# Deeper buffering of gathered expert rows and of output rows in the expert phase, using spare SBUF regions

A Trainium2 kernel in raw Bass, reviewed for correctness before it was run.

## The reference

~~~python
import numpy as np
import jax
import jax.numpy as jnp
def _softmax(x, axis=-1):
    return jax.nn.softmax(x, axis=axis)
def _gelu(x):
    return jax.nn.gelu(x, approximate=True)
def _silu(x):
    return jax.nn.silu(x)
def _sigmoid(x):
    return jax.nn.sigmoid(x)
def _layernorm(x, axis=-1, eps=1e-05):
    m = jnp.mean(x, axis=axis, keepdims=True)
    v = jnp.var(x, axis=axis, keepdims=True)
    return (x - m) / jnp.sqrt(v + eps)
def _scatter_add(tgt, idx, src, axis=0):
    return tgt.at[idx].add(src)
def _segment_sum(src, seg, n):
    return jax.ops.segment_sum(src, seg, n)
kernel_name = 'mk_xattn_ffn_d1_seqx_r4_fd9c96'
def setup_inputs(seed: int=0):
    np.random.seed(seed)
    _w = jnp.asarray
    def _rec_inputs():
        import jax
        import jax.numpy as jnp
        _rk = jax.random.key(seed)
        x = -0.0005207 + 1.001 * jax.random.normal(jax.random.fold_in(_rk, 1), (4, 512, 512), jnp.float32)
        _lenS = 512 - jax.random.randint(jax.random.fold_in(_rk, 7), (4,), 0, max(1, 512 // 4) + 1, jnp.int32)
        _lenS2 = 512 - jax.random.randint(jax.random.fold_in(_rk, 8), (4,), 0, max(1, 512 // 4) + 1, jnp.int32)
        _ctx_2048P = jax.random.normal(jax.random.fold_in(_rk, 12), (4, 16, 512), jnp.float32)
        _ctx_2048c = jax.random.dirichlet(jax.random.fold_in(_rk, 512), 0.3 * jnp.ones((16,), jnp.float32), (4, 512))
        _ctx_2048t = jnp.einsum('bsk,bkd->bsd', _ctx_2048c, _ctx_2048P)
        _ctx_2048t = _ctx_2048t * jax.lax.rsqrt(jnp.mean(jnp.square(_ctx_2048t)) + 1e-12) * 0.953939
        ctx_2048 = -5.72187e-05 + 0.999849 * (_ctx_2048t + 0.3 * jax.random.normal(jax.random.fold_in(_rk, 612), (4, 512, 512), jnp.float32))
        _validS = jnp.arange(512)[None, :] < _lenS[:, None]
        _validS2 = jnp.arange(512)[None, :] < _lenS2[:, None]
        _causal = jnp.tril(jnp.ones((512, 512), dtype=bool))
        mask_BxSx4224_bf0 = jnp.logical_not(jnp.ones((4, 512, 1056), dtype=bool))
        return (x, ctx_2048, mask_BxSx4224_bf0)
    x, ctx_2048, mask_BxSx4224_bf0 = _rec_inputs()
    def _L0_xattn_setup():
        import jax, jax.numpy as jnp
        import numpy as np
        import math
        DIM = 512
        B, Q_LEN, KV_LEN = (8, 128, 1024)
        key = jax.random.key(seed)
        ks = jax.random.split(key, 8)
        x = jax.random.normal(ks[0], (B, Q_LEN, DIM), dtype=jnp.float32)
        mask = jnp.zeros((B, Q_LEN, KV_LEN + Q_LEN), dtype=bool)
        k_cache = jax.random.normal(ks[1], (B, KV_LEN, DIM), dtype=jnp.float32)
        v_cache = jax.random.normal(ks[2], (B, KV_LEN, DIM), dtype=jnp.float32)
        scale = 1.0 / math.sqrt(DIM)
        wq = jax.random.normal(ks[3], (DIM, DIM), dtype=jnp.float32) * scale
        wk = jax.random.normal(ks[4], (DIM, DIM), dtype=jnp.float32) * scale
        wv = jax.random.normal(ks[5], (DIM, DIM), dtype=jnp.float32) * scale
        wo = jax.random.normal(ks[6], (DIM, DIM), dtype=jnp.float32) * scale
        return {'x': x, 'mask': mask, 'k_cache': k_cache, 'v_cache': v_cache, 'wq': wq, 'wk': wk, 'wv': wv, 'wo': wo}
    _L0_xattn_all = _L0_xattn_setup()
    _L0_xattn_in = {k: v for k, v in _L0_xattn_all.items() if k in ('wq', 'wk', 'wv', 'wo')}
    del _L0_xattn_all
    def _L0_ffn_setup():
        import jax, jax.numpy as jnp
        import numpy as np
        E = 64
        K = 6
        CAP = 128
        SCALE = 1.0
        H = 512
        I = 192
        SI = I * 2
        B, S = (2, 256)
        def _moe(x, gate_w, gate_up_proj, down_proj, shared_gate_w, shared_up_w, shared_down_w):
            b, s, h = x.shape
            T = b * s
            xf = x.reshape(T, h)
            scores = jax.nn.softmax(xf @ gate_w.T, axis=-1)
            topk_w, topk_idx = jax.lax.top_k(scores, K)
            topk_w = topk_w * SCALE
            flat_e = topk_idx.reshape(-1)
            order = jnp.argsort(flat_e)
            sorted_e = flat_e[order]
            sorted_tok = (order // K).astype(jnp.int32)
            sorted_w = topk_w.reshape(-1)[order]
            counts = jnp.zeros((E,), jnp.int32).at[flat_e].add(1)
            offsets = jnp.cumsum(counts) - counts
            pos = jnp.arange(T * K, dtype=jnp.int32) - offsets[sorted_e]
            buf_tok = jnp.full((E, CAP), T, jnp.int32).at[sorted_e, pos].set(sorted_tok, mode='drop')
            buf_w = jnp.zeros((E, CAP), x.dtype).at[sorted_e, pos].set(sorted_w, mode='drop')
            xp = jnp.concatenate([xf, jnp.zeros((1, h), x.dtype)], axis=0)
            gx = xp[buf_tok]
            gu = jnp.einsum('ech,ehi->eci', gx, gate_up_proj)
            g, u = jnp.split(gu, 2, axis=-1)
            hid = jax.nn.silu(g) * u
            eo = jnp.einsum('eci,eih->ech', hid, down_proj) * buf_w[..., None]
            routed = jnp.zeros((T + 1, h), x.dtype).at[buf_tok.reshape(-1)].add(eo.reshape(-1, h))[:T]
            shared = jax.nn.silu(xf @ shared_gate_w.T) * (xf @ shared_up_w.T) @ shared_down_w.T
            return (routed + shared).reshape(b, s, h)
        key = jax.random.key(seed)
        ks = jax.random.split(key, 7)
        x = jax.random.normal(ks[0], (B, S, H), jnp.float32)
        gate_w = jax.random.normal(ks[1], (E, H), jnp.float32) * 0.02
        gate_up_proj = jax.random.normal(ks[2], (E, H, 2 * I), jnp.float32) * 0.02
        down_proj = jax.random.normal(ks[3], (E, I, H), jnp.float32) * 0.02
        shared_gate_w = jax.random.normal(ks[4], (SI, H), jnp.float32) * 0.02
        shared_up_w = jax.random.normal(ks[5], (SI, H), jnp.float32) * 0.02
        shared_down_w = jax.random.normal(ks[6], (H, SI), jnp.float32) * 0.02
        return dict(x=x, gate_w=gate_w, gate_up_proj=gate_up_proj, down_proj=down_proj, shared_gate_w=shared_gate_w, shared_up_w=shared_up_w, shared_down_w=shared_down_w)
    _L0_ffn_all = _L0_ffn_setup()
    _L0_ffn_in = {k: v for k, v in _L0_ffn_all.items() if k in ('gate_w', 'gate_up_proj', 'down_proj', 'shared_gate_w', 'shared_up_w', 'shared_down_w')}
    del _L0_ffn_all
    return {'x': x, 'ctx_2048': ctx_2048, 'mask_BxSx4224_bf0': mask_BxSx4224_bf0, 'L0_xattn_wq': _L0_xattn_in['wq'], 'L0_xattn_wk': _L0_xattn_in['wk'], 'L0_xattn_wv': _L0_xattn_in['wv'], 'L0_xattn_wo': _L0_xattn_in['wo'], 'L0_ffn_gate_w': _L0_ffn_in['gate_w'], 'L0_ffn_gate_up_proj': _L0_ffn_in['gate_up_proj'], 'L0_ffn_down_proj': _L0_ffn_in['down_proj'], 'L0_ffn_shared_gate_w': _L0_ffn_in['shared_gate_w'], 'L0_ffn_shared_up_w': _L0_ffn_in['shared_up_w'], 'L0_ffn_shared_down_w': _L0_ffn_in['shared_down_w']}
def reference(x, ctx_2048, mask_BxSx4224_bf0, L0_xattn_wq, L0_xattn_wk, L0_xattn_wv, L0_xattn_wo, L0_ffn_gate_w, L0_ffn_gate_up_proj, L0_ffn_down_proj, L0_ffn_shared_gate_w, L0_ffn_shared_up_w, L0_ffn_shared_down_w):
    import jax
    import jax.numpy as jnp
    def _L0_xattn_ref(x, mask, k_cache, v_cache, wq, wk, wv, wo):
        import jax, jax.numpy as jnp
        import numpy as np
        import math
        DIM = 512
        B, Q_LEN, KV_LEN = (8, 128, 1024)
        q = jnp.einsum('bsd,ed->bse', x, wq)
        k_new = jnp.einsum('bsd,ed->bse', x, wk)
        v_new = jnp.einsum('bsd,ed->bse', x, wv)
        k = jnp.concatenate([k_cache, k_new], axis=1)
        v = jnp.concatenate([v_cache, v_new], axis=1)
        scale = 1.0 / math.sqrt(q.shape[-1])
        scores = jnp.einsum('bqd,bkd->bqk', q, k) * scale
        attn = jax.nn.softmax(scores, axis=-1)
        out = jnp.einsum('bqk,bkd->bqd', attn, v)
        return jnp.einsum('bqd,ed->bqe', out, wo)
    def _L0_ffn_ref(x, gate_w, gate_up_proj, down_proj, shared_gate_w, shared_up_w, shared_down_w):
        import jax, jax.numpy as jnp
        import numpy as np
        E = 64
        K = 6
        CAP = 128
        SCALE = 1.0
        H = 512
        I = 192
        SI = I * 2
        B, S = (2, 256)
        def _moe(x, gate_w, gate_up_proj, down_proj, shared_gate_w, shared_up_w, shared_down_w):
            b, s, h = x.shape
            T = b * s
            xf = x.reshape(T, h)
            scores = jax.nn.softmax(xf @ gate_w.T, axis=-1)
            topk_w, topk_idx = jax.lax.top_k(scores, K)
            topk_w = topk_w * SCALE
            flat_e = topk_idx.reshape(-1)
            order = jnp.argsort(flat_e)
            sorted_e = flat_e[order]
            sorted_tok = (order // K).astype(jnp.int32)
            sorted_w = topk_w.reshape(-1)[order]
            counts = jnp.zeros((E,), jnp.int32).at[flat_e].add(1)
            offsets = jnp.cumsum(counts) - counts
            pos = jnp.arange(T * K, dtype=jnp.int32) - offsets[sorted_e]
            buf_tok = jnp.full((E, CAP), T, jnp.int32).at[sorted_e, pos].set(sorted_tok, mode='drop')
            buf_w = jnp.zeros((E, CAP), x.dtype).at[sorted_e, pos].set(sorted_w, mode='drop')
            xp = jnp.concatenate([xf, jnp.zeros((1, h), x.dtype)], axis=0)
            gx = xp[buf_tok]
            gu = jnp.einsum('ech,ehi->eci', gx, gate_up_proj)
            g, u = jnp.split(gu, 2, axis=-1)
            hid = jax.nn.silu(g) * u
            eo = jnp.einsum('eci,eih->ech', hid, down_proj) * buf_w[..., None]
            routed = jnp.zeros((T + 1, h), x.dtype).at[buf_tok.reshape(-1)].add(eo.reshape(-1, h))[:T]
            shared = jax.nn.silu(xf @ shared_gate_w.T) * (xf @ shared_up_w.T) @ shared_down_w.T
            return (routed + shared).reshape(b, s, h)
        return _moe(x, gate_w, gate_up_proj, down_proj, shared_gate_w, shared_up_w, shared_down_w)
    x = x + _L0_xattn_ref(_layernorm(x, axis=-1), mask_BxSx4224_bf0, ctx_2048, ctx_2048, L0_xattn_wq, L0_xattn_wk, L0_xattn_wv, L0_xattn_wo)
    x = x + _L0_ffn_ref(_layernorm(x, axis=-1), L0_ffn_gate_w, L0_ffn_gate_up_proj, L0_ffn_down_proj, L0_ffn_shared_gate_w, L0_ffn_shared_up_w, L0_ffn_shared_down_w)
    return x
_drawn_inputs = setup_inputs
def setup_inputs(seed=0):
    import zlib
    import numpy as np
    out = dict(_drawn_inputs(seed))
    spreads = {}
    factors = {'L0_ffn_gate_w': 8.0,
     'L0_ffn_gate_up_proj': 8.0,
     'L0_ffn_down_proj': 8.0,
     'L0_ffn_shared_gate_w': 8.0,
     'L0_ffn_shared_up_w': 8.0,
     'L0_ffn_shared_down_w': 8.0}
    for name, (base, spread) in spreads.items():
        noise = np.random.default_rng([zlib.crc32(name.encode()), seed]).standard_normal(out[name].shape)
        drawn = base * np.exp(spread * noise) if base else spread * noise
        out[name] = jnp.asarray(drawn.astype(out[name].dtype))
    for name, factor in factors.items():
        out[name] = (out[name] * factor).astype(out[name].dtype)
    return out
~~~

## The kernel before

This version passed the check below.

Parts that the change does not touch are left out, as marked.

~~~python
from contextlib import ExitStack
import numpy as np
import concourse.bass as bass
from concourse import mybir
F32 = mybir.dt.float32
F32R = mybir.dt.float32r
BF16 = mybir.dt.bfloat16
I32 = mybir.dt.int32
U32 = mybir.dt.uint32
ALU = mybir.AluOpType
ACT = mybir.ActivationFunctionType
AX = mybir.AxisListType
P = 128
B, S, D = 4, 512, 512
T = B * S
C = D // P
NT = S // P
KV = 2 * S
E, K, CAP = 64, 6, 128
I = 192
SI = 2 * I
EPS = 1e-5
SCALE = float(D) ** -0.5
ROWS = T + CAP
OVER = float(1 << 20)
BANKS = 4
FIRST = [("xnT", i) for i in range(NT)] + [("q", m) for m in range(C)] + [("k", m) for m in range(C)] + [("v", 0)]
# ... lines 28 to 37 left out
GROUPS = {"first": FIRST, True: groups_of(True), False: groups_of(False)}
PER = len(GROUPS[True])
assert PER % BANKS == 0
AT = {key: {name: n for n, name in enumerate(groups)} for key, groups in GROUPS.items()}
SPLIT = {key: [g for g in groups if g[0] in ("xnT", "q", "k", "v", "pT", "av", "x2T")]
         for key, groups in GROUPS.items()}
SPLIT_AT = {key: {name: n for n, name in enumerate(groups)} for key, groups in SPLIT.items()}
FIRST_ITEMS = ["wq'", "wk'", "gate", "ctxT'", "wv'"]
ITEMS = ["ctx", "wo", "ctxT'", "wq'", "wk'", "wv'"]
LAST_ITEMS = ["ctx", "wo", "sg", "su", "sd"]
POINTS = 4 + 3 + 2 * C
AT_ONCE = 4
WSLOT = {"wq'": 0, "wk'": 1, "wv'": 0, "wo": 1}
# ... lines 51 to 56 left out
def item_index(key, name):
    if key == "first":
        return FIRST_ITEMS.index(name)
    return len(FIRST_ITEMS) + (ITEMS if key else LAST_ITEMS).index(name)
def item_place(b, key, name):
    return item_index(key, name) + (0 if key == "first" else b * len(ITEMS))
def attention_and_router(nc, ctx, sem, t, table, x2_rows, second_sum, x2T_kept, kept):
    def sb(name, shape, dt=F32):
        return ctx.enter_context(nc.sbuf_tensor(name, shape, dt))
    def pair(name, shape):
        return sb(name + "_hi", shape, F32R), sb(name + "_lo", shape, F32R)
    ident, slot, rows, own = kept.ident, kept.slot, kept.rows, kept.own
    stage = sb("stage", [P, 2, C * D])
    w = pair("w", [P, 2, C * D])
# ... lines 71 to 137 left out
    bank = ctx.enter_context(nc.psum_tensor("bank", [P, BANKS, 512], F32))
    scores = ctx.enter_context(nc.psum_tensor("scores", [P, 2, KV], F32))
# ... lines 140 to 188 left out
    out_v = t["out"][0:T, :].rearrange("(b i p) d -> b i p d", b=B, p=P)
    x2_v = x2_rows[0:T, :].rearrange("(b i p) d -> b i p d", b=B, p=P)
    ctx_v = t["ctx"].rearrange("(b i p) d -> b p i d", b=B, p=P)
    weight_source = {"wq'": t["wqT"], "wk'": t["wkT"], "wv'": t["wvT"], "wo": t["woT"],
# ... lines 193 to 226 left out
    def sync(sp, before_last_rows):
        def load_item(b, key, name, source_batch=None):
            n = item_place(b, key, name)
            sp.wait_ge(item_low, n + 1)
# ... lines 231 to 280 left out
        sp.dma_start(table.rearrange("(s e) b -> s (e b)", s=CAP), pad_rows).then_inc(pads_stored, 16)
        sp.dma_start(x2_rows[T:ROWS, :], zero_rows).then_inc(pads_stored, 16)
        sp.dma_start(t["out"][T:ROWS, :], zero_rows).then_inc(pads_stored, 16)
        sp.wait_ge(pads_stored, 48)
        zeros = x2_rows[T:ROWS, :]
        sp.dma_start(second_sum[0:T, :].rearrange("(n p) d -> n p d", p=P),
                     zeros.unsqueeze(0).to_broadcast([T // P, P, D])).then_inc(kept.sum_cleared, 16)
# ... lines 288 to 291 left out
    def gpsimd(pool):
# ... lines 293 to 299 left out
        pool.iota(own[:, :], [[P, T // P]], base=0, channel_multiplier=1,
                  allow_small_or_imprecise_dtypes=True)
        link(pool.memset(ident[:, :], 0.0))
        pads = pbuf[:, 0, 0:2 * E].rearrange("p (e b) -> p e b", b=2)
        link(pool.iota(pads[:, :, 0], [[0, E]], base=T, channel_multiplier=1,
                       allow_small_or_imprecise_dtypes=True))
        pool.nop().then_inc(const_ready, 1)
        pool.affine_select(out=ident[:, :], in_=ident[:, :], compare_op=ALU.not_equal, fill=1.0,
                           base=0, pattern=[[-1, P]], channel_multiplier=1)
        pool.memset(half[:, :], -0.5)
# ... lines 310 to 324 left out
        def body(b, more):
# ... lines 326 to 334 left out
            for i in range(NT):
# ... lines 336 to 339 left out
                for k in range(K):
                    turn = i * K + k - AT_ONCE
                    if turn >= 0:
                        pool.wait_ge(paced, (b + 1) * POINTS + turn * POINTS // (NT * K - AT_ONCE) + 1)
                    pool.indirect_dma_start(
                        out=table, out_offset=bass.IndirectOffsetOnAxis(ap=slot[:, i, k:k + 1], axis=0),
                        in_=rows[:, i, k, :], in_offset=None, bounds_check=E * CAP - 1,
                        oob_is_err=False).then_inc(scattered, 16)
            pool.wait_ge(scattered, (b + 1) * 16 * NT * K)
# ... lines 349 to 469 left out
    def vector(dve, two):
# ... lines 471 to 485 left out
        def layernorm_stats(by_tile=False):
# ... lines 487 to 493 left out
            link(last)
            dve.tensor_scalar(veps[:, :], mv[:, :, 1], EPS, None, ALU.add).then_inc(var_ready, 1)
        def layernorm_apply():
            for i in range(NT):
                dve.tensor_scalar(xn[:, i, :], xn[:, i, :], mv[:, i, 0:1], rstd[:, i:i + 1],
                                  ALU.subtract, ALU.mult).then_inc(xn_ready, 1)
        def maximum(b, i):
            dve.wait_ge(scores_full, b * NT + i + 1)
            link(dve.reduce_max(mx[:, i:i + 1], scores[:, i % 2, :], AX.X))
            dve.tensor_scalar(negmax[:, i:i + 1], mx[:, i:i + 1], -SCALE, None,
                              ALU.mult).then_inc(negmax_ready, 1)
        def last_routes(b, after):
            products = kept.products
            tmp = products[0][:, 0:3 * E].rearrange("p (a e) -> p a e", e=E)
            two.dve_hid(dve, 0)
            two.dve_weights(dve, 0, 1)
            two.dve_low(dve, 0)
            low_logits = products[3][:, 0:2 * E].rearrange("p (i e) -> p i e", e=E)
            for n in range(2):
                tiles = (2 * n, 2 * n + 1)
# ... lines 514 to 520 left out
            link(last)
            dve.tensor_scalar(negtop[:, :], top8[:, :, 0], -1.0, None, ALU.mult).then_inc(negtop_ready, 1)
            for i in range(NT):
                last = dve.max_index(arg8[:, i, :], top8[:, i, :], logits[:, i, :])
# ... lines 525 to 531 left out
            hot_of = hot.rearrange("p (i k) e -> p i k e", k=K)
            third = [products[k][:, 0:NT * E].rearrange("p (i e) -> p i e", e=E) for k in range(3)]
            for k in range(3):
                last = dve.tensor_tensor(third[k], hot_of[:, :, 2 * k, :], hot_of[:, :, 2 * k + 1, :], ALU.add)
# ... lines 536 to 541 left out
            for i in range(NT):
                last = dve.tensor_tensor(products[i][:, 0:K * E].rearrange("p (k e) -> p k e", e=E), hot_of[:, i, :, :],
                                         pos[:, i, :].unsqueeze(1).to_broadcast([P, K, E]), ALU.mult)
            link(last)
            dve.nop().then_inc(group_taken, 1)
            for i in range(NT):
                last = dve.tensor_reduce(posk[:, i, :], products[i][:, 0:K * E]
                                         .rearrange("p (k e) -> p k e", e=E), AX.X, ALU.add)
            link(last)
# ... lines 551 to 557 left out
            after(("tab", 0))
            added = bank_of(False, ("tab", 0))[:, 0:E]
            dve.scalar_tensor_tensor(out=tmp[:, 0, :], in0=added, scalar=0.0,
                                     in1=own[:, 0:1].to_broadcast([P, E]), op0=ALU.not_equal, op1=ALU.mult)
            link(dve.tensor_tensor(tmp[:, 1, :], added, kept.tab[:, :, 0], ALU.add))
            link(dve.tensor_tensor(kept.idx_all[:, 0:E], tmp[:, 1, :], tmp[:, 0, :], ALU.subtract))
            dve.nop().then_inc(group_taken, 1)
# ... lines 565 to 588 left out
        def body(b, more):
# ... lines 590 to 619 left out
            else:
                low_item(b, more, "su")
                dve.tensor_scalar(value, tok[:, :], -float(T), None, ALU.add)
            l(("av", 2), ("av", 3))
            if more:
# ... lines 625 to 631 left out
            for i in range(NT):
# ... lines 633 to 639 left out
                link(dve.bn_aggr(mv2[:, i, :], stats2[:, i, :]))
                dve.tensor_scalar(veps2[:, i:i + 1], mv2[:, i, 1:2], EPS, None,
                                  ALU.add).then_inc(var_ready, 1)
                if i:
# ... lines 644 to 669 left out
            link(last)
            dve.tensor_scalar(negtop[:, :], top8[:, :, 0], -1.0, None, ALU.mult).then_inc(negtop_ready, 1)
            for i in range(NT):
                last = dve.max_index(arg8[:, i, :], top8[:, i, :], logits[:, i, :])
# ... lines 674 to 718 left out
            dve.tensor_copy(earlier[:, 0, :], earlier[:, NT, :])
            link(dve.tensor_scalar(tok[:, :], tok[:, :], float(S), None, ALU.add))
        dve.nop().then_inc(group_taken, BANKS)
        dve.nop().then_inc(item_low, 2)
# ... lines 723 to 743 left out
    def tensor(pe, two):
        def cols(n, width=P):
            return slice(n * width, (n + 1) * width)
        ALL = slice(None)
        def project(b, key, *groups, pace=False):
            for group in groups:
# ... lines 750 to 752 left out
                if kind == "v":
                    terms = [(at(xnT, ALL, c, cols(m)), at(wt, ALL, c, ALL)) for c in range(C)]
                else:
                    terms = [(at(wt, ALL, c, cols(m)), at(xnT, ALL, c, ALL)) for c in range(C)]
                chain(key, group, terms, pace)
        def at(operand, *index):
            return tuple(h[index] for h in operand)
        def claim(b, key, group):
            pe.wait_ge(group_taken, place(b, key, group) + 1)
# ... lines 762 to 771 left out
        def transposes(b, key, group, source):
            claim(b, key, group)
            for j in range(4):
                last = pe.transpose(bank_of(key, group)[:, cols(j)], source[:, cols(j)], ident[:, :])
            last.then_inc(group_full, 1)
        def scores_of(b, i, new_keys=None):
            if i >= 2:
                pe.wait_ge(exp_done, b * NT + i - 1)
            for half_, keys in ((0, ctxT), (1, kT)):
                if half_ and new_keys:
                    new_keys()
                for c in range(C):
                    last = product(pe, scores[:, i % 2, cols(half_, S)], at(qT, ALL, c, cols(i)),
                                   at(keys, ALL, c, ALL), c == 0, c == C - 1)
                    if i >= 2 and c == C - 2:
                        last.then_inc(paced, 1)
            last.then_inc(scores_full, 1)
        def last_routes(b):
            two.pe_up(pe, 0)
            for n in range(2):
                claim(b, False, ("logits", n))
                for i in (2 * n, 2 * n + 1):
                    taken(b, False, ("x2T", i))
                    for c in range(C):
                        sides = gate[:, c, :, :].rearrange("p h e -> p (h e)")
                        out = bank_of(False, ("logits", n))[:, cols(i % 2, 2 * E)]
                        pe.matmul(out, x2T[0][:, c, cols(i)], sides, start=c == 0, stop=False)
                        last = pe.matmul(out, x2T[1][:, c, cols(i)], sides, start=False, stop=c == C - 1)
                last.then_inc(group_full, 1)
            two.pe_gate(pe, 1)
# ... lines 802 to 804 left out
            for i in range(NT):
                pos = bank_of(False, ("pos", 0))[:, cols(i, E)]
                pe.matmul(pos, ones[:, :], earlier[:, 0, :], start=True, stop=False)
                for o in range(i):
# ... lines 809 to 833 left out
        def body(b, more):
            def pT_of(i):
                pe.wait_ge(exp_done, b * NT + i + 1)
                for n in (2 * i, 2 * i + 1):
                    transposes(b, more, ("pT", n), pbuf[:, i % 2, cols(n % 2, 512)])
            def next_xnT(*tiles):
                for i in tiles:
# ... lines 841 to 852 left out
            for m in range(C):
                claim(b, more, ("av", m))
                for c in range(2 * C):
                    if m == 0 and c == C:
                        taken(b, more, ("v", C - 1))
                    last = product(pe, bank_of(more, ("av", m)), at(cx if c < C else v, ALL, c % C, cols(m)),
                                   at(pT, ALL, c, ALL), c == 0, c == 2 * C - 1)
                    if c % C == C - 2:
# ... lines 861 to 868 left out
            for i in range(NT):
                claim(b, more, ("wo", i))
                for c in range(C):
                    if i == 0:
                        taken(b, more, ("av", c))
                    last = product(pe, bank_of(more, ("wo", i)), at(qT, ALL, c, cols(i)),
                                   at(wo, ALL, c, ALL), c == 0, c == C - 1)
                last.then_inc(group_full, 1)
# ... lines 877 to 908 left out
            for i in range(NT):
                if i % 2 == 0:
                    pe.wait_ge(chosen_ready, b + 1)
                    claim(b, more, ("pos", i // 2))
                pos = bank_of(more, ("pos", i // 2))[:, cols(i % 2, E)]
                pe.matmul(pos, before[:, :], chosen_b[:, i, :], start=True, stop=False)
                last = pe.matmul(pos, ones[:, :], earlier[:, i, :], start=False, stop=True)
# ... lines 916 to 920 left out
        for n in range(24):
            pe.transpose(scores[:, 0, cols(n % 4)], ident[:, :], ident[:, :])
        for i in range(NT):
            pe.wait_ge(xn_ready, i + 1)
# ... lines 925 to 928 left out
        for turn, (still, moving) in enumerate(((wq[0], xnT[0]), (wq[0], xnT[1]), (wq[1], xnT[0]))):
# ... lines 930 to 933 left out
            for m in range(C):
                if turn == 0:
                    claim(0, "first", ("q", m))
                for c in range(C):
                    last = pe.matmul(bank_of("first", ("q", m)), still[:, c, cols(m)], moving[:, c, :],
                                     start=turn == 0 and c == 0, stop=turn == 2 and c == C - 1)
                if turn == 2:
                    last.then_inc(group_full, 1)
        item(0, "first", "wk'")
        project(0, "first", *[("k", m) for m in range(C)])
        item(0, "first", "wv'")
        project(0, "first", ("v", 0))
        taken(0, "first", ("q", C - 1))
        item(0, "first", "ctxT'")
        scores_of(0, 0, lambda: taken(0, "first", ("k", C - 1)))
        scores_of(0, 1)
        for b in range(B - 1):
            body(b, True)
        body(B - 1, False)
    return Programs(sync, gpsimd, scalar, vector, tensor)
def product(pe, out, still, moving, first, last):
    pe.matmul(out, still[0], moving[0], start=first, stop=False)
    pe.matmul(out, still[0], moving[1], start=False, stop=False)
    return pe.matmul(out, still[1], moving[0], start=False, stop=last)
GU = C * 2 * I
HP = 2 * P
ROW = GU + D
RAW = 4
GU_SLOTS = 2
DN_SLOTS = 3
EO = 4
PAIRS = [(b, m) for b in (0, B - 1, *range(1, B - 1)) for m in range(3)]
LEAD_PAIRS = 4
LEAD_TILES = 2
TILES_OF = {b: [(b, i) for i in range(NT)] for b in range(B)}
def shared_events(batches):
    order, tiles = [], list(TILES_OF[0][LEAD_TILES:])
    for b in batches:
        halves = [(side, n) for n, pair in enumerate(PAIRS) if pair[0] == b and n >= LEAD_PAIRS
                  for side in ("gate", "up")]
        while tiles:
            order += [halves.pop(0), ("down", tiles.pop(0))]
        order += halves
        tiles = list(TILES_OF[b])
    return order + [("down", tile) for tile in tiles]
LAST = B - 2
STAGE_EVENTS = shared_events((B - 1, *range(1, LAST)))
TAIL_EVENTS = [(side, n) for n, pair in enumerate(PAIRS) if pair[0] == LAST for side in ("gate", "up")] + \
    [("down", tile) for tile in TILES_OF[LAST]]
EVENTS = STAGE_EVENTS + TAIL_EVENTS
EVENT_AT, BEGUN_AT = {}, {}
for _k, _event in enumerate(STAGE_EVENTS):
    EVENT_AT[3 * _k + (_event[0] != "down")] = _event
    if _event[0] != "down":
        BEGUN_AT[3 * _k] = _event
assert max(EVENT_AT) < E - 4
for _k, _event in enumerate(TAIL_EVENTS[:2]):
    BEGUN_AT[E - 4 + 2 * _k], EVENT_AT[E - 3 + 2 * _k] = _event, _event
for _k, _event in enumerate(TAIL_EVENTS[2:]):
    EVENT_AT[E + _k] = _event
STEPS = max(EVENT_AT) + 2
SPLITS = {}
_at = 0
for _n in range(LEAD_PAIRS - 1, len(PAIRS)):
    _before = PAIRS[(_n // 3 - 1) * 3][0]
    _at = max(_at + 1, EVENTS.index(("down", TILES_OF[_before][-1])))
    if ("up", _n) in EVENTS:
        _at = max(_at, EVENTS.index(("up", _n)))
    SPLITS[EVENTS[_at]] = _n
EVENT_STEP = {event: step for step, event in EVENT_AT.items()}
SETS = [("shared", tile) for tile in TILES_OF[0][:LEAD_TILES]]
for _e in range(E):
    SETS.append(("expert", _e))
    if _e in EVENT_AT and EVENT_AT[_e][0] == "down":
        SETS.append(("shared", EVENT_AT[_e][1]))
CHAINED = len(SETS)
SETS += [("shared", tile) for tile in TILES_OF[LAST]]
SET_NO = {what: r for r, what in enumerate(SETS)}
assert len(SETS) == E + T // P and len(SETS) % 2 == 0
PIECES = [("gu", 0, 0), ("gu", 0, 1), ("gu", 1, 0), ("gu", 1, 1), ("dn", 0, 0), ("gu", 2, 0), ("gu", 2, 1),
          ("dn", 1, 0), ("dn", 2, 0)]
LEAD = len(PIECES)
for _e in range(3, E):
    PIECES += [("gu", _e, 0), ("gu", _e, 1), ("dn", _e, 0)]
PIECE_NO = {piece: n for n, piece in enumerate(PIECES)}
def experts(nc, ctx, sem, t, table, x2_rows, second_sum, x2T_kept, kept):
    def sb(name, shape, dt=F32):
        return ctx.enter_context(nc.sbuf_tensor(name, shape, dt))
    KB = 256
    HALF = GU // 2
    def halves(t):
        return t[:, 0:HALF], t[:, HALF:GU]
    raw = [sb(f"raw{n}", [P, ROW]) for n in range(2)]
    rest = [sb(f"rest{n}", [P, D]) for n in range(2)]
    gu = [(halves(sb("gu_hi0", [P, GU], F32R)), halves(sb("gu_lo0", [P, GU], F32R)))]
    raw.append(sb("raw2", [P, ROW]))
    sb("above_raw2", [P, D])
    gu_hi1 = sb("gu_hi1", [P, GU], F32R)
    sb("above_gu_hi1", [P, D])
    ssilu, shid, products = [], [], []
    for to, name in ((ssilu, "ssilu"), (shid, "shid")):
        for n in range(2):
            sb(f"above_{name}{n}", [P, 3 * D])
            to.append(sb(f"{name}{n}", [P, D])[:, :])
    raw.append(sb("raw3", [P, ROW]))
    sb("above_raw3", [P, D])
    dn_lo2 = sb("dn_lo2", [P, D], F32R)
    gu_lo1 = [sb("gu_lo1_0", [P, HALF], F32R)[:, :]]
    silu = [sb("silu0", [P, KB])]
    dn = [(sb(f"dn_hi{n}", [P, 2 * D], F32R), sb(f"dn_lo{n}", [P, D], F32R)) for n in range(2)]
    gu_lo1.append(sb("gu_lo1_1", [P, HALF], F32R)[:, :])
    silu.append(sb("silu1", [P, KB]))
    gu.append((halves(gu_hi1), gu_lo1))
    for n, above in enumerate((3, 3, 15, 7)):
        sb(f"above_product{n}", [P, above * D])
        products.append(sb(f"product{n}", [P, D])[:, :])
    kept.products = products
    xg = sb("xg", [P, 3, D])
    hid = sb("hid", [P, 2, HP])
    hidT = sb("hidT_hi", [P, 2, HP], F32R), sb("hidT_lo", [P, 2, HP], F32R)
    eo_more = sb("eo", [P, 2, D])
    eo = products[2:4] + [eo_more[:, n, :] for n in range(2)]
    xgT = sb("xgT_hi", [P, 2, D], F32R), sb("xgT_lo", [P, 2, D], F32R)
    dn.append((sb("dn_hi2", [P, 2 * D], F32R), dn_lo2))
    ident, tab, idx_all = kept.ident, kept.tab, kept.idx_all
    ps_hidT = ctx.enter_context(nc.psum_tensor("ps_hidT", [P, 512], F32))
    ps_xgT = ctx.enter_context(nc.psum_tensor("ps_xgT", [P, 512], F32))
    ps_dn = ctx.enter_context(nc.psum_tensor("ps_dn", [P, 2, 512], F32))
    ps_gu = ctx.enter_context(nc.psum_tensor("ps_gu", [P, 2, 512], F32))
    ps_sh = ctx.enter_context(nc.psum_tensor("ps_sh", [P, 2, 512], F32))
    raw_loaded = [sem(f"raw_loaded{n}") for n in range(RAW)]
    rest_loaded = [sem(f"rest_loaded{n}") for n in range(2)]
    gathered = [sem(f"gathered{n}") for n in range(3)]
    weights_high = sem("weights_high")
    weights_split = sem("weights_split")
    xgT_full = sem("xgT_full")
    xgT_high = sem("xgT_high")
    xgT_low = sem("xgT_low")
    gu_full = sem("gu_full")
    silu_ready = sem("silu_ready")
    hid_made = sem("hid_made")
    hidT_full = sem("hidT_full")
    hidT_high = sem("hidT_high")
    hidT_low = sem("hidT_low")
    sgate_full = sem("sgate_full")
    sup_full = sem("sup_full")
    ssilu_ready = sem("ssilu_ready")
    shid_made = sem("shid_made")
    shidT_high = sem("shidT_high")
    shidT_low = sem("shidT_low")
    dn_full = sem("dn_full")
    eo_ready = sem("eo_ready")
    added = [sem("added0"), sem("added1")]
    last_summed = sem("last_summed")
    summed = sem("summed")
    def gate_up_of(n, part):
        return raw[n % RAW][:, part * HALF:(part + 1) * HALF]
    def rest_rows(n):
        return (slice(0, I - P), slice(I - P, P))[::1 if n % 2 == 0 else -1]
    def cols(n, width=P):
        return slice(n * width, (n + 1) * width)
    def pair_banks(n):
# ... lines 1096 to 1098 left out
    def load_weights(sp, n):
        if n >= RAW:
            sp.wait_ge(weights_split, PIECE_NO["dn", n - RAW, 0] + 1)
        sp.dma_start(raw[n % RAW][:, :], t["expert"][n]).then_inc(raw_loaded[n % RAW], 16)
        if n % 2 == 0:
            if n >= 4:
# ... lines 1105 to 1113 left out
        sp.dma_start(tab[:, :, :].rearrange("p e b -> p (e b)"),
                     table.rearrange("(s e) b -> s (e b)", s=CAP)).then_inc(kept.tab_loaded, 16)
        sp.wait_ge(kept.group_full, kept.attended)
        load_x2T(sp, 0)
        sp.wait_ge(kept.item_low, kept.shared_split)
        load_weights(sp, 0)
        load_weights(sp, 1)
    def sync(sp):
        sp.wait_ge(kept.group_full, kept.projected)
        load_weights(sp, 2)
        sp.wait_ge(sup_full, 3)
        load_x2T(sp, 1)
        sp.wait_ge(kept.routed, 1)
        for n in range(3, 7):
            load_weights(sp, n)
        for e in range(E):
            if e == E - 12:
                sp.wait_ge(sup_full, 6)
                load_x2T(sp, 2)
            if e + 7 < E:
                load_weights(sp, e + 7)
    def gpsimd(pool):
        def index(what):
            kind, n = what
            n = n if kind == "expert" else E + n[0] * NT + n[1]
            return bass.IndirectOffsetOnAxis(ap=idx_all[:, n:n + 1], axis=0)
        def gather(e):
            if e >= E:
                return
            if e >= 3:
                pool.wait_ge(xgT_full, e - 2)
            pool.indirect_dma_start(out=xg[:, e % 3, :], out_offset=None, in_=x2_rows,
                                    in_offset=index(("expert", e))).then_inc(gathered[e % 3], 16)
        def add_rows(what):
            r = SET_NO[what]
            if r >= 2:
                pool.wait_ge(added[r % 2], r // 2 * 16)
            pool.wait_ge(eo_ready, r + 1)
            pool.indirect_dma_start(out=(t["out"], second_sum)[r % 2], out_offset=index(what),
                                    in_=eo[r % EO], in_offset=None,
                                    compute_op=ALU.add).then_inc(added[r % 2], 16)
        pool.wait_ge(kept.x2_stored, 16 * NT * B)
        pool.wait_ge(kept.base_stored, 16 * NT * (B + 1))
        pool.wait_ge(kept.idx_ready, 1)
        for e in range(3):
            gather(e)
        pool.wait_ge(kept.sum_cleared, 32)
        gather(3)
        add_rows(("shared", (0, 0)))
        gather(4)
        gather(5)
        add_rows(("shared", (0, 1)))
        gather(6)
        for e in range(E):
            gather(e + 7)
            add_rows(("expert", e))
            if e in EVENT_AT and EVENT_AT[e][0] == "down":
                add_rows(("shared", EVENT_AT[e][1]))
        def merge(first, past):
            return pool.dma_start(t["out"][first * S:past * S, :], second_sum[first * S:past * S, :],
                                  accum_op=ALU.add, max_dma_last_dim=4 * 2048)
        for n in range(2):
            pool.wait_ge(added[n], CHAINED // 2 * 16)
        merge(LAST, LAST + 1).then_inc(last_summed, 16)
        merge(0, LAST).then_inc(summed, 16)
        merge(LAST + 1, B).then_inc(summed, 16)
        pool.wait_ge(last_summed, 16)
        for tile in TILES_OF[LAST]:
            r = SET_NO["shared", tile]
            pool.wait_ge(eo_ready, r + 1)
            pool.indirect_dma_start(out=t["out"], out_offset=index(("shared", tile)), in_=eo[r % EO],
                                    in_offset=None, compute_op=ALU.add).then_inc(summed, 16)
        pool.wait_ge(summed, 32 + 16 * NT)
    def act_weights(act, first, past):
        for kind, n, part in PIECES[first:past]:
            act.wait_ge(raw_loaded[n % RAW], n // RAW * 16 + 16)
            if kind == "gu":
                act.activation(gu[n % GU_SLOTS][0][part], gate_up_of(n, part), ACT.Copy).then_inc(weights_high, 1)
            else:
                hi, (own_rows, _) = dn[n % DN_SLOTS][0], rest_rows(n)
                act.activation(hi[:, 0:D], raw[n % RAW][:, GU:ROW], ACT.Copy)
                act.wait_ge(rest_loaded[n // 2 % 2], n // 4 * 16 + 16)
                act.activation(hi[own_rows, D:2 * D], rest[n // 2 % 2][own_rows, :], ACT.Copy).then_inc(weights_high, 1)
    def act_silu(act, n):
        act.wait_ge(sgate_full, n + 1)
        if n >= 2:
            act.wait_ge(shid_made, n - 1)
        act.activation(ssilu[n % 2], pair_banks(n)[:, 0, :], ACT.Silu).then_inc(ssilu_ready, 1)
    def act_high(act, n):
        act.wait_ge(shid_made, n + 1)
        act.activation(kept.shidT[0][:, n % 3, :], shid[n % 2], ACT.Copy).then_inc(shidT_high, 1)
    def scalar(act):
        def high_xgT(e):
            act.wait_ge(xgT_full, e + 1)
            act.activation(xgT[0][:, e % 2, :], ps_xgT[:, :], ACT.Copy).then_inc(xgT_high, 1)
        def high_hidT(e):
            act.wait_ge(hidT_full, e + 1)
            act.activation(hidT[0][:, e % 2, :], ps_hidT[:, 0:HP], ACT.Copy).then_inc(hidT_high, 1)
        def gate(e):
            act.wait_ge(gu_full, e + 1)
            act.activation(silu[e % 2][:, 0:I], ps_gu[:, e % 2, 0:I], ACT.Silu).then_inc(silu_ready, 1)
        def out_rows(what):
            r = SET_NO[what]
            act.wait_ge(dn_full, r + 1)
            if r >= EO:
                act.wait_ge(added[r % 2], (r // 2 - 1) * 16)
            scale = tab[:, what[1], 1:2] if what[0] == "expert" else 1.0
            act.activation(eo[r % EO], ps_dn[:, r % 2, :], ACT.Copy, scale=scale).then_inc(eo_ready, 1)
        act_silu(act, 3)
        high_xgT(0)
        out_rows(("shared", (0, 0)))
        gate(0)
        high_xgT(1)
        act.wait_ge(kept.routed, 1)
        act_weights(act, 4, 5)
        high_xgT(2)
        out_rows(("shared", (0, 1)))
        act_weights(act, 5, 7)
        gate(1)
        high_xgT(3)
        high_hidT(0)
        act_weights(act, 7, LEAD)
        def step(e):
            kind, n = EVENT_AT[e - 1] if e - 1 in EVENT_AT else (None, None)
            if kind == "down":
                out_rows(("shared", n))
            elif kind == "gate":
                act_silu(act, n)
            if e + 1 < E:
                high_hidT(e + 1)
            if e < E:
                out_rows(("expert", e))
            if e + 3 < E:
                act_weights(act, PIECE_NO["gu", e + 3, 0], PIECE_NO["gu", e + 3, 0] + 1)
            if e + 2 < E:
# ... lines 1249 to 1283 left out
    def low_xgT(dve, e):
        dve.wait_ge(xgT_high, e + 1)
        subtract(dve, xgT[1][:, e % 2, :], ps_xgT[:, :], xgT[0][:, e % 2, :]).then_inc(xgT_low, 1)
    def up(dve, e):
        dve.wait_ge(silu_ready, e + 1)
# ... lines 1289 to 1297 left out
    def vector(dve):
# ... lines 1299 to 1308 left out
        def step(e):
            kind, n = EVENT_AT[e - 1] if e - 1 in EVENT_AT else (None, None)
            if kind == "up":
                dve_hid(dve, n)
# ... lines 1313 to 1332 left out
        if side == 0 and chunks[0] == 0:
            if b != B - 1 and m == 0:
                pe.wait_ge(kept.x2T_loaded[b // 2], 64 if b == 1 else 32)
            if n == len(PAIRS) - 2:
                pe.wait_ge(hid_made, E)
            elif banks_before(n):
                pe.wait_ge(shid_made, banks_before(n))
        w = (kept.sg, kept.su)[side]
        for c in range(*chunks):
            last = product(pe, out, [h[:, c * SI + m * P:c * SI + (m + 1) * P] for h in w],
                           [h[:, c, :] for h in x], c == 0, c == C - 1)
        if chunks[1] == C:
            last.then_inc(full, 1)
    def pe_gate(pe, n, chunks=(0, C)):
        pe_half(pe, n, 0, sgate_full, chunks)
    def pe_up(pe, n, chunks=(0, C)):
        pe_half(pe, n, 1, sup_full, chunks)
    def shared_down(pe, tile):
        b, i = tile
        r = SET_NO["shared", tile]
        if i == 0:
            pe.wait_ge(shidT_low, max(n for n, pair in enumerate(PAIRS) if pair[0] == b) + 1)
        if r >= 2:
            pe.wait_ge(eo_ready, r - 1)
        for m in range(3):
            last = product(pe, ps_dn[:, r % 2, :], [h[:, m, cols(i)] for h in kept.shidT],
                           [h[:, m, :] for h in kept.sd], m == 0, m == 2)
        last.then_inc(dn_full, 1)
    def rows(pe, e):
        pe.wait_ge(gathered[e % 3], e // 3 * 16 + 16)
        if e:
            pe.wait_ge(xgT_low, e)
        for c in range(C):
            last = pe.transpose(ps_xgT[:, cols(c)], xg[:, e % 3, cols(c)], ident[:, :])
        last.then_inc(xgT_full, 1)
    def gate_up(pe, e):
        pe.wait_ge(xgT_low, e + 1)
        if e < 2:
            pe.wait_ge(shid_made, 3)
        else:
            pe.wait_ge(hid_made, e - 1)
        w = gu[e % GU_SLOTS]
        for c in range(C):
            if c % 2 == 0:
                pe.wait_ge(weights_split, PIECE_NO["gu", e, c // 2] + 1)
            last = product(pe, ps_gu[:, e % 2, 0:2 * I], [h[:, e % 2, cols(c)] for h in xgT],
                           [h[c // 2][:, cols(c % 2, 2 * I)] for h in w], c == 0, c == C - 1)
        last.then_inc(gu_full, 1)
    def pe_prologue(pe):
        rows(pe, 0)
        shared_down(pe, (0, 0))
        gate_up(pe, 0)
        rows(pe, 1)
    def tensor(pe):
        def transpose_hidden(e):
            pe.wait_ge(hid_made, e + 1)
            if e:
                pe.wait_ge(hidT_low, e)
            for c in range(2):
                last = pe.transpose(ps_hidT[:, cols(c)], hid[:, e % 2, cols(c)], ident[:, :])
            last.then_inc(hidT_full, 1)
        def down(e):
            r = SET_NO["expert", e]
            pe.wait_ge(hidT_low, e + 1)
            pe.wait_ge(weights_split, PIECE_NO["dn", e, 0] + 1)
# ... lines 1398 to 1409 left out
        def step(e):
# ... lines 1411 to 1416 left out
            if e + 4 < E:
                rows(pe, e + 4)
            (kind, n), chunks = (None, None), (0, C // 2)
            if e in BEGUN_AT:
                kind, n = BEGUN_AT[e]
# ... lines 1422 to 1442 left out
def build(nc, t):
    table = nc.dram_tensor("table", (E * CAP, 2), F32, kind="Internal").ap()
    x2_rows = nc.dram_tensor("x2_rows", (ROWS, D), F32, kind="Internal").ap()
    second_sum = nc.dram_tensor("second_sum", (ROWS, D), F32, kind="Internal").ap()
    x2T_kept = nc.dram_tensor("x2T_kept", (B - 1, 2, P, C * S), F32, kind="Internal").ap()
    with ExitStack() as ctx:
        def sem(name):
            return ctx.enter_context(nc.semaphore(name))
        kept = Kept()
        kept.ident = ctx.enter_context(nc.sbuf_tensor("ident", [P, P], F32))
        kept.own = ctx.enter_context(nc.sbuf_tensor("own", [P, T // P], F32))
        kept.slot = ctx.enter_context(nc.sbuf_tensor("slot", [P, NT, K], I32))
        kept.rows = ctx.enter_context(nc.sbuf_tensor("rows", [P, NT, K, 2], F32))
        kept.tab = ctx.enter_context(nc.sbuf_tensor("tab", [P, E, 2], F32))
        kept.idx_all = ctx.enter_context(nc.sbuf_tensor("idx_all", [P, E + T // P], I32))
        kept.tab_loaded = sem("tab_loaded")
        with ExitStack() as memory:
            one = attention_and_router(nc, memory, sem, t, table, x2_rows, second_sum, x2T_kept, kept)
        with ExitStack() as memory:
            two = experts(nc, memory, sem, t, table, x2_rows, second_sum, x2T_kept, kept)
            block = memory.enter_context(nc.Block())
            @block.sync
# ... lines 1465 to 1483 left out
def kernel(x, ctx_2048, mask_BxSx4224_bf0, L0_xattn_wq, L0_xattn_wk, L0_xattn_wv, L0_xattn_wo,
# ... lines 1485 to 1496 left out
    arrays = {
# ... lines 1498 to 1507 left out
        "shared_down": chunked(arr(L0_ffn_shared_down_w).T),
        "expert": np.concatenate([gate_up, down[:, 0:P]], axis=2),
        "rest": np.ascontiguousarray(down[:, P:I]).reshape(E // 2, P, D),
    }
    nc = bacc.Bacc("TRN2", target_bir_lowering=False, num_devices=1)
    t = {name: nc.dram_tensor(name + "_in", a.shape, mybir.dt.from_np(a.dtype), kind="ExternalInput").ap()
         for name, a in arrays.items()}
    t["out"] = nc.dram_tensor("out_rows", (ROWS, D), F32, kind="ExternalOutput").ap()
# ... lines 1516 to 1519 left out
~~~

## The change

The change lets the expert phase gather token rows further ahead and lets the scatter-adds lag further behind the PSUM evacuation. Gather buffers go from three to five and output-row buffers from four to six. No SBUF is added: three unnamed one-row spacers become `eo_below`, `xg_below` and `eo_above`, and `products[0]`, a routing temporary, becomes the fifth gather buffer. Semaphore thresholds and the slot arithmetic are rewritten in terms of `XG` and `EO`, and the gather prologue is rewritten.

~~~diff
--- before.py
+++ after.py
@@ -960,9 +960,10 @@
 ROW = GU + D
 RAW = 4
 GU_SLOTS = 2
 DN_SLOTS = 3
-EO = 4
+EO = 6
+XG = 5
 PAIRS = [(b, m) for b in (0, B - 1, *range(1, B - 1)) for m in range(3)]
 LEAD_PAIRS = 4
 LEAD_TILES = 2
 TILES_OF = {b: [(b, i) for i in range(NT)] for b in range(B)}
@@ -1026,18 +1027,18 @@
     raw = [sb(f"raw{n}", [P, ROW]) for n in range(2)]
     rest = [sb(f"rest{n}", [P, D]) for n in range(2)]
     gu = [(halves(sb("gu_hi0", [P, GU], F32R)), halves(sb("gu_lo0", [P, GU], F32R)))]
     raw.append(sb("raw2", [P, ROW]))
-    sb("above_raw2", [P, D])
+    eo_below = sb("eo_below", [P, D])
     gu_hi1 = sb("gu_hi1", [P, GU], F32R)
-    sb("above_gu_hi1", [P, D])
+    xg_below = sb("xg_below", [P, D])
     ssilu, shid, products = [], [], []
     for to, name in ((ssilu, "ssilu"), (shid, "shid")):
         for n in range(2):
             sb(f"above_{name}{n}", [P, 3 * D])
             to.append(sb(f"{name}{n}", [P, D])[:, :])
     raw.append(sb("raw3", [P, ROW]))
-    sb("above_raw3", [P, D])
+    eo_above = sb("eo_above", [P, D])
     dn_lo2 = sb("dn_lo2", [P, D], F32R)
     gu_lo1 = [sb("gu_lo1_0", [P, HALF], F32R)[:, :]]
     silu = [sb("silu0", [P, KB])]
     dn = [(sb(f"dn_hi{n}", [P, 2 * D], F32R), sb(f"dn_lo{n}", [P, D], F32R)) for n in range(2)]
@@ -1047,13 +1048,14 @@
     for n, above in enumerate((3, 3, 15, 7)):
         sb(f"above_product{n}", [P, above * D])
         products.append(sb(f"product{n}", [P, D])[:, :])
     kept.products = products
-    xg = sb("xg", [P, 3, D])
+    xg_here = sb("xg", [P, 3, D])
+    xg = [xg_here[:, n, :] for n in range(3)] + [xg_below[:, :], products[0]]
     hid = sb("hid", [P, 2, HP])
     hidT = sb("hidT_hi", [P, 2, HP], F32R), sb("hidT_lo", [P, 2, HP], F32R)
     eo_more = sb("eo", [P, 2, D])
-    eo = products[2:4] + [eo_more[:, n, :] for n in range(2)]
+    eo = products[2:4] + [eo_more[:, n, :] for n in range(2)] + [eo_below[:, :], eo_above[:, :]]
     xgT = sb("xgT_hi", [P, 2, D], F32R), sb("xgT_lo", [P, 2, D], F32R)
     dn.append((sb("dn_hi2", [P, 2 * D], F32R), dn_lo2))
     ident, tab, idx_all = kept.ident, kept.tab, kept.idx_all
     ps_hidT = ctx.enter_context(nc.psum_tensor("ps_hidT", [P, 512], F32))
@@ -1062,9 +1064,9 @@
     ps_gu = ctx.enter_context(nc.psum_tensor("ps_gu", [P, 2, 512], F32))
     ps_sh = ctx.enter_context(nc.psum_tensor("ps_sh", [P, 2, 512], F32))
     raw_loaded = [sem(f"raw_loaded{n}") for n in range(RAW)]
     rest_loaded = [sem(f"rest_loaded{n}") for n in range(2)]
-    gathered = [sem(f"gathered{n}") for n in range(3)]
+    gathered = [sem(f"gathered{n}") for n in range(XG)]
     weights_high = sem("weights_high")
     weights_split = sem("weights_split")
     xgT_full = sem("xgT_full")
     xgT_high = sem("xgT_high")
@@ -1139,12 +1141,12 @@
             return bass.IndirectOffsetOnAxis(ap=idx_all[:, n:n + 1], axis=0)
         def gather(e):
             if e >= E:
                 return
-            if e >= 3:
-                pool.wait_ge(xgT_full, e - 2)
-            pool.indirect_dma_start(out=xg[:, e % 3, :], out_offset=None, in_=x2_rows,
-                                    in_offset=index(("expert", e))).then_inc(gathered[e % 3], 16)
+            if e >= XG:
+                pool.wait_ge(xgT_full, e - XG + 1)
+            pool.indirect_dma_start(out=xg[e % XG], out_offset=None, in_=x2_rows,
+                                    in_offset=index(("expert", e))).then_inc(gathered[e % XG], 16)
         def add_rows(what):
             r = SET_NO[what]
             if r >= 2:
                 pool.wait_ge(added[r % 2], r // 2 * 16)
@@ -1159,14 +1161,15 @@
             gather(e)
         pool.wait_ge(kept.sum_cleared, 32)
         gather(3)
         add_rows(("shared", (0, 0)))
-        gather(4)
-        gather(5)
+        for e in range(4, 7):
+            gather(e)
         add_rows(("shared", (0, 1)))
-        gather(6)
+        gather(7)
+        gather(8)
         for e in range(E):
-            gather(e + 7)
+            gather(e + 9)
             add_rows(("expert", e))
             if e in EVENT_AT and EVENT_AT[e][0] == "down":
                 add_rows(("shared", EVENT_AT[e][1]))
         def merge(first, past):
@@ -1215,9 +1218,9 @@
         def out_rows(what):
             r = SET_NO[what]
             act.wait_ge(dn_full, r + 1)
             if r >= EO:
-                act.wait_ge(added[r % 2], (r // 2 - 1) * 16)
+                act.wait_ge(added[r % 2], ((r - EO) // 2 + 1) * 16)
             scale = tab[:, what[1], 1:2] if what[0] == "expert" else 1.0
             act.activation(eo[r % EO], ps_dn[:, r % 2, :], ACT.Copy, scale=scale).then_inc(eo_ready, 1)
         act_silu(act, 3)
         high_xgT(0)
@@ -1358,13 +1361,13 @@
             last = product(pe, ps_dn[:, r % 2, :], [h[:, m, cols(i)] for h in kept.shidT],
                            [h[:, m, :] for h in kept.sd], m == 0, m == 2)
         last.then_inc(dn_full, 1)
     def rows(pe, e):
-        pe.wait_ge(gathered[e % 3], e // 3 * 16 + 16)
+        pe.wait_ge(gathered[e % XG], e // XG * 16 + 16)
         if e:
             pe.wait_ge(xgT_low, e)
         for c in range(C):
-            last = pe.transpose(ps_xgT[:, cols(c)], xg[:, e % 3, cols(c)], ident[:, :])
+            last = pe.transpose(ps_xgT[:, cols(c)], xg[e % XG][:, cols(c)], ident[:, :])
         last.then_inc(xgT_full, 1)
     def gate_up(pe, e):
         pe.wait_ge(xgT_low, e + 1)
         if e < 2:
~~~

## The check

The check is the build for the chip, then a run in the instruction-level simulator with its race detector on. The run must end, and the outputs must be finite and agree with the reference within bounds. The ways it can end:

A. it passes
B. a data race: two accesses to the same memory (SBUF, PSUM or DRAM) that nothing orders, a PSUM bank conflict among them
C. a semaphore race: a wait that different increments can meet, or an increment or clear that is not ordered with a wait and can change what the wait sees
D. deadlock or hang: instructions wait on each other for ever, whether the build finds the cycle, the simulator stops, or the run times out
E. NaN or inf turns up in an output or on the way
F. wrong values: finite, but they differ from the reference by more than the check allows
G. a read of memory that was never written or still holds another tile's data, or an access out of bounds
H. the build refuses the kernel: no space, an operand or instruction that the hardware rules do not allow, or a check of the builder such as low-precision accumulation
I. the chip stops the program with an error

## The review, before the run

**Gather ring.** The writer is `indirect_dma_start(out=xg[e % XG], ...)` and the reader is the four transposes in `rows`. Reuse waits on `xgT_full >= e - XG + 1`. That is the increment of `rows(e - 5)`, the last reader of the same slot.

`rows(e)` waits on `gathered[e % XG]` for `e // XG * 16 + 16`. For e = 63 this is slot 3 and 208, and e = 3, 8, ..., 63 gives 13 gathers, or 208. Gather e+5 cannot be issued until `rows(e)` has passed its own wait, so each semaphore has one DMA in flight. The Trainium skill's DMA page says only the full 16 proves that the data landed, and these waits ask for full multiples.

**Pool order and deadlock.** In the loop `gather(e + 9)` waits for `xgT_full >= e + 5`. The old `gather(e + 7)` waited for `e + 5` too. In the prologue gathers 3 and 4 no longer wait, and 5 to 8 wait for 1, 2, 3 and 4. Before `add_rows(("shared", (0, 1)))` the highest wait is now 2, where it was 3. Before the loop it is still 4. No wait is stricter, so no new cycle appears. All 64 gathers are issued once: 0–2, 3, 4–6, 7, 8, then 9 to 63.

**Output ring.** The reader of `eo[r - 6]` is scatter-add r-6, which is increment `(r - 6) // 2 + 1` on `added[r % 2]`. The new wait `((r - EO) // 2 + 1) * 16` is that number, because EO is even and parity is kept. `add_rows` waits for `r // 2 * 16` before issuing, so each parity is serial.

In the tail, r = 76..79 increments `summed` instead of `added`. Their waits refer to r = 70..73, all inside `CHAINED` = 76. They use slots 4, 5, 0 and 1, which are distinct.

**Spacers against the attention phase.** The new tensors replace spacers of equal size in the same order, so no address moves and no space is added.
- Counting in D columns, `stage` is 8, `w_hi` 8 and `w_lo` 8. `eo_below` is therefore chunk 0 of slot 1 of `w_lo`, the low half of `wo`. `gu_hi1` already overwrites chunks 1–3 of it. `eo_below` is first written at r = 4 (expert 2), long after the `wo` products.
- `xg_below` is the next D columns, exactly the size of `gate` at [C, 2, E]. Gather 3 no longer waits for `xgT_full`, but the Pool engine has waited for `idx_ready`. The logits products, the last visible readers of `gate`, feed that through `group_full` and the vector engine's routing.
- `eo_above` is first written at r = 5 (expert 3). By then the scalar engine has passed `act.wait_ge(kept.routed, 1)` and several PE completions.
- Data kept for the expert phase fits in the other spacers: sg, su, sd and shidT take 24 D, and two x2T pairs take 16 D. The remaining spacers hold 12 + 6 + 15 + 7 = 40 D, so the three single-D ones appear free.

**`products[0]` as gather slot 4.** This place deserves the least trust. `last_routes` holds `tmp` there and reads it for `kept.idx_all[:, 0:E]`. Gather 4 follows `idx_ready` and `eo_ready >= 1`, so that read is ordered before it.

The third plane of `tmp` has no visible use. A read of it after `idx_ready`, for instance while table weights are added, would race with gather 4. An in-place add to `kept.tab[:, :, 1]` needs no temporary, so this is unlikely. `products[2]` is already overwritten by the scalar engine before its `routed` wait, so early reuse of these temporaries is established.

**Other checks.**
- Shapes: every element of `xg` and `eo` is a [P, D] view, and `xg[e % XG][:, cols(c)]` slices a view as other code does.
- Initialisation: each gather writes all 128 rows, and each activation writes all of its slot.
- PSUM use, index tables and arithmetic order within each sum are untouched.
- Two more semaphores are allocated, of the 256 on the core, of which some are reserved.

Chances: A 86%, B 8%, C 1%, D 1%, E 0.5%, F 1.5%, G 1%, H 1%, I 0%.
Forecast: A

## The result

The version failed with a data race.

~~~text
RaceCondition: Single-core race (core 0)
WRITE(product0) without proper synchronization with prior op WRITE(product0) that updates gathered4 to 16, but this WRITE only waited on gathered4 >= 0. The prior op is SDMA packets on SWDGE queue 0 (qPoolDynamic) engines 0,1,2,3,4,5,6,7,8,9,10,11,12,13,14,15 (#77 on engine 0).
Prior Instruction I-787 :  PL DMACopy out=[dt.float32@product0_set:[[512, 128], [1, 512]]] in=[dt.float32@x2_rows_set:[[512, 2176], [1, 512]], dt.int32@idx_all_set+4:[[80, 128], [1, 1]], R[Pool_last_index_785]] queue=qPoolDynamic mode=Copy oob_is_err=True cce_op=AluOpType.bypass single_packet=False ant_dge_precooked=False  update:S[gathered4]+=16
Current Instruction I-4074 : DVE TensorTensor wait:S[group_full]>=161 out=[dt.float32@product0_set+128:[[512, 128], [1, 64]]] in=[dt.float32@bank_set:[[2048, 128], [1, 64]], dt.float32@tab_set+1:[[128, 128], [2, 64]]] op=AluOpType.add  update:S[vec_step]++1
~~~

## The repair

A later version passed the same check. Against the failing version:

~~~diff
--- before.py
+++ after.py
@@ -1022,21 +1022,21 @@
         return ctx.enter_context(nc.sbuf_tensor(name, shape, dt))
     KB = 256
     HALF = GU // 2
     def halves(t):
         return t[:, 0:HALF], t[:, HALF:GU]
     raw = [sb(f"raw{n}", [P, ROW]) for n in range(2)]
     rest = [sb(f"rest{n}", [P, D]) for n in range(2)]
     gu = [(halves(sb("gu_hi0", [P, GU], F32R)), halves(sb("gu_lo0", [P, GU], F32R)))]
     raw.append(sb("raw2", [P, ROW]))
-    eo_below = sb("eo_below", [P, D])
+    xg_below = sb("xg_below", [P, D])
     gu_hi1 = sb("gu_hi1", [P, GU], F32R)
-    xg_below = sb("xg_below", [P, D])
+    xg_above = sb("xg_above", [P, D])
     ssilu, shid, products = [], [], []
     for to, name in ((ssilu, "ssilu"), (shid, "shid")):
         for n in range(2):
             sb(f"above_{name}{n}", [P, 3 * D])
             to.append(sb(f"{name}{n}", [P, D])[:, :])
     raw.append(sb("raw3", [P, ROW]))
     eo_above = sb("eo_above", [P, D])
     dn_lo2 = sb("dn_lo2", [P, D], F32R)
     gu_lo1 = [sb("gu_lo1_0", [P, HALF], F32R)[:, :]]
@@ -1044,23 +1044,23 @@
     dn = [(sb(f"dn_hi{n}", [P, 2 * D], F32R), sb(f"dn_lo{n}", [P, D], F32R)) for n in range(2)]
     gu_lo1.append(sb("gu_lo1_1", [P, HALF], F32R)[:, :])
     silu.append(sb("silu1", [P, KB]))
     gu.append((halves(gu_hi1), gu_lo1))
     for n, above in enumerate((3, 3, 15, 7)):
         sb(f"above_product{n}", [P, above * D])
         products.append(sb(f"product{n}", [P, D])[:, :])
     kept.products = products
     xg_here = sb("xg", [P, 3, D])
-    xg = [xg_here[:, n, :] for n in range(3)] + [xg_below[:, :], products[0]]
+    xg = [xg_here[:, n, :] for n in range(3)] + [xg_below[:, :], xg_above[:, :]]
     hid = sb("hid", [P, 2, HP])
     hidT = sb("hidT_hi", [P, 2, HP], F32R), sb("hidT_lo", [P, 2, HP], F32R)
     eo_more = sb("eo", [P, 2, D])
-    eo = products[2:4] + [eo_more[:, n, :] for n in range(2)] + [eo_below[:, :], eo_above[:, :]]
+    eo = products[2:4] + [eo_more[:, n, :] for n in range(2)] + [products[0], eo_above[:, :]]
     xgT = sb("xgT_hi", [P, 2, D], F32R), sb("xgT_lo", [P, 2, D], F32R)
     dn.append((sb("dn_hi2", [P, 2 * D], F32R), dn_lo2))
     ident, tab, idx_all = kept.ident, kept.tab, kept.idx_all
     ps_hidT = ctx.enter_context(nc.psum_tensor("ps_hidT", [P, 512], F32))
     ps_xgT = ctx.enter_context(nc.psum_tensor("ps_xgT", [P, 512], F32))
     ps_dn = ctx.enter_context(nc.psum_tensor("ps_dn", [P, 2, 512], F32))
     ps_gu = ctx.enter_context(nc.psum_tensor("ps_gu", [P, 2, 512], F32))
     ps_sh = ctx.enter_context(nc.psum_tensor("ps_sh", [P, 2, 512], F32))
     raw_loaded = [sem(f"raw_loaded{n}") for n in range(RAW)]
~~~

## Which parts matter

Each of these was run through the same check:

- only the part of the repair at lines 1057 to 1057 (from `eo = products[2:4] + [eo_more[:, n, :] for n in range(2)] + [eo_below[`) of the failing version: failed with a data race, as before
- the repair without its part at lines 1053 to 1053 (from `xg = [xg_here[:, n, :] for n in range(3)] + [xg_below[:, :], products[`) of the failing version: failed with a data race, as before

## Why

**The two accesses.** Both touch `products[0]`, and the change made it the fifth gather slot with `xg = [...] + [xg_below[:, :], products[0]]`. The prior op in the message writes all 512 columns of `product0`, takes its offsets from `idx_all_set+4` and raises `gathered4` to 16. Index column 4 is expert 4, and 4 % 5 = 4, so this is `gather(4)`, the first use of that slot.

The current op is a vector-engine add. It writes 64 columns from `product0_set+128` and reads a PSUM bank and `tab_set+1` with step 2. Column 128 is 2 × E, so the output is the third plane of `tmp = products[0][:, 0:3 * E]`, and the second input is `kept.tab[:, :, 1]`, the weight half of the table. The instruction's own line is not printed.

**Why nothing orders them.** On the Pool engine, `gather(4)` follows `pool.wait_ge(kept.idx_ready, 1)`, `pool.wait_ge(kept.sum_cleared, 32)` and `add_rows(("shared", (0, 0)))`. That last call is r = 0 and waits for `eo_ready >= 1`.

The scalar engine gives that increment in `out_rows(("shared", (0, 0)))`, which stands before `act.wait_ge(kept.routed, 1)`. It uses scale 1.0, so it does not need the table weights either.

By its name `idx_ready` covers the indices, though its increment is not printed; none of these Pool gates shows that the weight add is done. The add itself carries the wait `group_full >= 161`, and the printed waits on `gathered[...]` are all in `rows` on the tensor engine. That is "this WRITE only waited on gathered4 >= 0". In this run the gather came first.

In the printed code, the expert phase before the change used `products[2:4]` from that list, not `products[0]`. `products[0]` stayed a routing temporary, so the late add was harmless.

**The repair.** The line that removes the race is the new `xg`, whose last slot is `xg_above[:, :]` instead of `products[0]`. Both partial runs fit this, but they do not isolate it. Changing only the `eo` line fails with a data race, and the whole repair without the `xg` line also fails with a data race. In both, gather slot 4 is still `products[0]`, but that buffer is then output slot 4 as well, which is a conflict of its own, and their messages are not printed.

The new `eo` line, with `products[0]` as slot 4, supplies the output slot that the gathers took away. Slot 4 is first written at r = 4. `SETS` begins with two shared tiles, then experts 0, 1 and 2, so r = 4 is expert 2. The scalar engine reaches it after `act.wait_ge(kept.routed, 1)`, a gate that the gather lacked.

Renaming the spacers provides `xg_above` and moves gather slot 3 one place down. By itself it does not bear on the race.

This is a cure by placement. The early, DMA-written buffer moves to memory that routing no longer uses, and the routing temporary goes to a later writer. No wait was added and the checker was not silenced.

**Not settled.** The line that raises `kept.routed` is not printed. Its order after the weight add is inferred from its name and from the full repair passing. The new `xg` line together with the renames, but without the new `eo` line, was not run; by the code it would leave `eo_below` undefined. Keeping `products[0]` in the gather ring and making the Pool engine wait for `kept.routed` before `gather(4)` was not run.

## On a chip

Yes, it could do harm without any error: if the add lands after the gather and before `rows(4)` has read the slot, columns 128 to 191 of expert 4's rows hold table weights, and if the gather lands between the add and a later read of that plane, the reader gets token rows. This rests on the code and on the Trainium skill's page "Trainium Architecture — The Big Picture", which says engines run in parallel and unsynchronised access to the same memory is a real hazard. No chip run is shown, so how often the timing would hit is unknown.

## The review in hindsight

The review found the place and then talked itself out of it. It named `products[0]` as the least trusted spot and wrote that a read of the third plane after `idx_ready`, "for instance while table weights are added, would race with gather 4". It then set this aside with "An in-place add to `kept.tab[:, :, 1]` needs no temporary, so this is unlikely" and forecast A, with 8% on B.

That step assumed the shape of an instruction that is left out. Not knowing its line is no fault, but printed code pointed the other way. `tmp` is cut to `3 * E`, and the visible index code uses planes 0 and 1 only, so a third user was likely. The scalar engine also waits on `kept.routed`, a semaphore separate from `idx_ready`. That suggests routing work continues after the indices are done, and the printed Pool code has no wait on `kept.routed` before `gather(4)`.

The second argument was weaker: "`products[2]` is already overwritten by the scalar engine before its `routed` wait, so early reuse of these temporaries is established." That shows something about `products[2]` only. The lifetime of `products[0]` needed its own ordering line. The review gave one for the read that makes `kept.idx_all`, but none for the third plane.

The reuse counts of the gather and output rings, which the review cleared, are not what failed.

## What to carry to other kernels

When a scratch buffer from an earlier phase becomes a slot in a ring, find its last access and check that the first new writer waits for something raised after that access has completed. A semaphore for one result of a phase, such as the indices, does not by itself show that the rest of that phase is done. Do not carry one temporary's lifetime over to its neighbour in the same list. Where slots can be exchanged, consider giving the late-freed buffer to the writer that starts later, as the passing version did, and check that this writer too waits for the last access; starting later is not an ordering.
